# A change to a kernel

A Trainium2 kernel in raw Bass. Each change is traced through the code before it is run; then its result is given, and at the end why.

## The inputs

The reference program's inputs, by name, type and shape:

~~~text
L0_attn_x: float32 [16, 512, 256]
L0_attn_time_mix_k: float32 [1, 1, 256]
L0_attn_time_mix_v: float32 [1, 1, 256]
L0_attn_time_mix_r: float32 [1, 1, 256]
L0_attn_time_decay: float32 [16, 16]
L0_attn_time_first: float32 [16, 16]
L0_attn_Wk: float32 [256, 256]
L0_attn_Wv: float32 [256, 256]
L0_attn_Wr: float32 [256, 256]
L0_attn_Wo: float32 [256, 256]
L0_attn_ln_g: float32 [256]
L0_attn_ln_b: float32 [256]
L0_ffn_gate_weight: float32 [8, 256]
L0_ffn_w_gate: float32 [8, 128, 256]
L0_ffn_w_up: float32 [8, 128, 256]
L0_ffn_w_down: float32 [8, 256, 128]
L0_ffn_ws_gate: float32 [256, 256]
L0_ffn_ws_up: float32 [256, 256]
L0_ffn_ws_down: float32 [256, 256]
~~~

## The kernel

This version passes the check below. Parts that the changes do not touch are left out, as marked.

~~~python
from contextlib import ExitStack
import concourse.bass as bass
from concourse import mybir
F32 = mybir.dt.float32
F16 = mybir.dt.float16
U32 = mybir.dt.uint32
ALU = mybir.AluOpType
ACT = mybir.ActivationFunctionType
P = 128
EPS = 1e-5
TOPK = 2
ROUTE_SCALE = 2.5
W_SCALE = 256.0
W_UNSCALE = 1.0 / W_SCALE
STEPS = 20
HALF = STEPS // 2
def upto(s, per=1, part=0):
    i, off = s
    return i * per + (off * per + part + 1)
def residuals(phase, s, n_seq):
    i, off = s
    if phase == "A":
        return 2 if isinstance(i, int) and i + off == 0 else i * 4 + off * 4
    return min(4 * (i + off) + 6, 4 * n_seq) if isinstance(i, int) else i * 4 + (off * 4 + 6)
def step_tables(n_chunks, n_shared):
    pe_pre = {0: [("router_turn", 0, "A")], 11: [("router_turn", -1, "B")]}
    pe_mid = {2: [("scan_turn", -1)], 4: [("turn", -1, "o2")], 5: [("out_proj", -1)],
              7: [("turn", -1, "3")], 8: [("router", -1, "B")], 13: [("turn", 0, "2")],
              16: [("turn", 1, "1")], 18: [("router", 1, "A")], 0: [("r_proj", -1)]}
    pe_post = {17: [("kv_proj", 0, 0)], 18: [("kv_proj", 0, 1)]}
    act_pre = {0: [("router_turned", 0, "A")],
               11: [("router_turned", -1, "B")],
               18: [("k_copy", 0, 0)], 19: [("k_copy", 0, 1)]}
    act_post = {0: [("r_copy", -1, 0), ("r_copy", -1, 1)],
                2: [("o_copy", -1, 0), ("o_copy", -1, 1)],
                4: [("o_affine", -1, 0), ("o_affine", -1, 1), ("o_hi", -1, 0), ("o_hi", -1, 1)],
                7: [("x_hi", -1, "3", 0), ("x_hi", -1, "3", 1)],
                13: [("mix_in", 0, 0), ("mix_in", 0, 1)],
                15: [("mix_hi", 0, 0), ("mix_hi", 0, 1)],
                16: [("x_hi", 1, "1", 0), ("x_hi", 1, "1", 1), ("mix_hi", 0, 2), ("mix_hi", 0, 3)],
                18: [("mix_hi", 0, 4), ("mix_hi", 0, 5)]}
    dve_pre = {0: [("scan", -1, 1)], 1: [("receptance", -1)],
               3: [("stats", -1, "o")], 5: [("o_lo", -1, 0), ("o_lo", -1, 1)],
               6: [("stats", -1, "3")], 8: [("x_lo", -1, "3", 0), ("x_lo", -1, "3", 1)],
               10: [("combine", -1, "B")],
               12: [("stats", 0, "2")], 13: [("norm", 0, "2")], 14: [("shift_diff", 0)],
               15: [("mix", 0, 0), ("mix", 0, 1)], 16: [("mix", 0, 2), ("mix", 0, 3)],
               17: [("x_lo", 1, "1", 0), ("x_lo", 1, "1", 1), ("mix_lo", 0, 2), ("mix_lo", 0, 3)],
               18: [("kv", 0, 0), ("mix", 0, 4), ("mix", 0, 5)],
               19: [("kv", 0, 1), ("mix_lo", 0, 4), ("mix_lo", 0, 5)]}
    dve_post = {0: [("bonus", -1, 0), ("bonus", -1, 1)], 1: [("residual", -2, "B")],
                3: [("norm", -1, "o")], 5: [("out_residual", -1)], 6: [("norm", -1, "3")],
                8: [("top2", -1, "B")], 11: [("residual", 0, "A")],
                14: [("stats", 1, "1")], 15: [("norm", 1, "1")],
                16: [("mix_lo", 0, 0), ("mix_lo", 0, 1)],
                18: [("top2", 1, "A")], 19: [("combine", 1, "A"), ("scan", 0, 0)]}
    tables = {e: [] for e in ("pe", "act", "dve", "pool", "sp")}
    for k in range(STEPS):
        f, c = ("A", k) if k < HALF else ("B", k - HALF)
        seq = 0 if f == "A" else -1
        back = {n: (("A", k - n, 0) if k - n < HALF else ("B", k - n - HALF, -1)) if k >= n
                else ("B", HALF + k - n, -2) for n in (1, 2)}
        pe = pe_pre.get(k, []) + [("gate_up", seq, f, c)]
        if c >= n_shared:
            pe.append(("spread", seq, f, c))
        pe += pe_mid.get(k, []) + [("down", back[2][2], back[2][0], back[2][1])] + pe_post.get(k, [])
        tables["pe"].append(pe)
        last = (back[1][2], back[1][0], back[1][1])
        tables["act"].append([("hidden_hi", *last)] + act_pre.get(k, []) + [("silu", seq, f, c)]
                             + act_post.get(k, []))
        weigh = [("weigh", seq, f, c)] if c >= n_shared else []
        tables["dve"].append([("hidden_lo", *last)] + dve_pre.get(k, []) + [("gated", seq, f, c)]
                             + weigh + dve_post.get(k, []))
        tables["pool"].append({3: [("rstd", -1, "o")], 6: [("rstd", -1, "3")],
                               8: [("route_weights", -1, "B")], 12: [("rstd", 0, "2")],
                               14: [("rstd", 1, "1")], 18: [("route_weights", 1, "A")]}.get(k, []))
        tables["sp"].append({1: [("store", -2)], 11: [("load", 1)]}.get(k, []))
    return tables
def program(nc, x, w_chunks, w_attn, w_router, channels, out):
    NSEQ, T, C = x.shape
    NCH = w_chunks.shape[0]
    KC = C // P
    NT = T // P
    NE = w_router.shape[2]
    NSH = NCH - NE
    GU = 2 * KC * P
    assert NCH == HALF and T == 512 and C == 256
    MIX_K, MIX_V, MIX_R, DECAY, FIRST, LN_G, LN_B = range(7)
    WAHEAD = 3
    PHASE = {"1": "A", "3": "B"}
    tables = step_tables(NCH, NSH)
    FIRST_I, LOOP_I, END_I = -1, NSEQ - 1, NSEQ + 2
    prologue = [(i, k) for i in range(FIRST_I, 2) for k in range(STEPS) if (i, k) < (1, 2)]
    epilogue = [(i, k) for i in range(LOOP_I, END_I) for k in range(STEPS) if (i, k) >= (LOOP_I, 2)]
    def live(i, off):
        return not isinstance(i, int) or 0 <= i + off < NSEQ
    def walk(eng, table, do):
        def steps(i, k):
            for what, off, *args in table[k]:
                if live(i, off):
                    do[what]((i, off), *args)
        for i, k in prologue:
            steps(i, k)
        with eng.Fori(1, LOOP_I) as i:
            for k in range(2, STEPS):
                steps(i, k)
            for k in (0, 1):
                for what, off, *args in table[k]:
                    do[what]((i, off + 1), *args)
        for i, k in epilogue:
            steps(i, k)
    OUT_BANK, RING, SPREAD = 0, (2, 3, 4, 5), (6, 7)
    USES = {"gate_up": 2, "turn": 2, "scan_turn": 2, "out_proj": 2, "kv_proj": 2, "r_proj": 2,
            "router": 1}
    SPREADS = ("spread", "router_turn")
    banks = {}
    n_ring = n_spread = 0
    for k in [*range(2, STEPS), 0, 1]:
        for what, off, *args in tables["pe"][k]:
            for b in range(USES.get(what, 0)):
                banks[what, *args, b] = RING[n_ring % 4]
                n_ring += 1
            if what in SPREADS:
                banks[what, *args, 0] = SPREAD[n_spread % 2]
                n_spread += 1
    assert n_ring % 4 == 0 and n_spread % 2 == 0
    before, held = {}, {}
    for i in range(FIRST_I, END_I):
        for k in range(STEPS):
            for what, off, *args in tables["pe"][k]:
                if live(i, off):
                    for b in range(USES.get(what, 0) or (what in SPREADS)):
                        bank = banks[what, *args, b]
                        if bank in held:
                            t, s = held[bank]
                            before[what, *args, b, i + off] = (t, s - i - off)
                        held[bank] = ((what, *args, b), i + off)
    with ExitStack() as ctx:
        def sb(name, shape, dt=F32):
            return ctx.enter_context(nc.sbuf_tensor(name, shape, dt))
        def sem(name):
            return ctx.enter_context(nc.semaphore(name))
        ps = ctx.enter_context(nc.psum_tensor("ps", [P, 8, 512], F32))
# ... lines 144 to 156 left out
        def tile_at(n):
            return arena[:, (6 + 2 * n) * T:(8 + 2 * n) * T].rearrange("p (m t) -> p m t", m=KC)
        diff, k_sb, kv_sb, state, r_sb, o_aff = (tile_at(n) for n in range(6))
# ... lines 160 to 169 left out
        ones = sb("ones", [P, NT, TOPK])
        route_scale = sb("route_scale", [P, NT, TOPK])
        x0 = sb("x0", [P, NT, C])
        x1 = sb("x1", [P, NT, C])
        x2 = sb("x2", [P, NT, C])
        x3 = sb("x3", [P, NT, C])
        o_tok = sb("o_tok", [P, NT, C])
        LNS = ("1", "2", "o", "3")
        normed = {n: sb(f"normed{n}", [P, NT, C]) for n in ("1", "2", "3")} | {"o": o_tok}
        ln_in = {"1": x0, "2": x1, "o": o_tok, "3": x2}
        stat = {n: sb(f"stat{n}", [P, NT, 6]) for n in LNS}
        mean_var = {n: sb(f"mean_var{n}", [P, NT, 2]) for n in LNS}
        var_eps = {n: sb(f"var_eps{n}", [P, NT]) for n in LNS}
        rstd_t = {n: sb(f"rstd{n}", [P, NT]) for n in LNS}
        xh = {f: sb(f"xh{f}", [P, KC, T], F16) for f in "AB"}
        xl = {f: sb(f"xl{f}", [P, KC, T], F16) for f in "AB"}
        shifted = sb("shifted", [P, KC, T + 1])
# ... lines 187 to 190 left out
        silu_t = sb("silu_t", [P, 2, T])
        gated_t = sb("gated_t", [P, 2, T])
        hid = sb("hid", [P, 2, T])
        hid_h = sb("hid_h", [P, 4, T], F16)
        hid_l = sb("hid_l", [P, 4, T], F16)
        logits = {f: sb(f"logits{f}", [P, NT, NE]) for f in "AB"}
        best = {f: sb(f"best{f}", [P, NT, NE]) for f in "AB"}
        best_at = {f: sb(f"best_at{f}", [P, NT, NE], U32) for f in "AB"}
# ... lines 199 to 210 left out
        comb_t = {f: sb(f"comb_t{f}", [2 * NE, T], F16) for f in "AB"}
        w_in = [sem(f"w_in{c}") for c in range(NCH)]
        attn_in, router_in, chan_in = sem("attn_in"), sem("router_in"), sem("chan_in")
        x_in, stored = sem("x_in"), sem("stored")
        w_hi_done, w_split = sem("w_hi_done"), sem("w_split")
        const_set, consts = sem("const_set"), sem("consts")
        gate_done = {f: sem(f"gate_done{f}") for f in "AB"}
# ... lines 218 to 230 left out
        norm_done = {n: sem(f"norm_done{n}") for n in LNS}
# ... lines 232 to 249 left out
        comb_done = {f: sem(f"comb_done{f}") for f in "AB"}
        comb_turned = {f: sem(f"comb_turned{f}") for f in "AB"}
        comb_copied = {f: sem(f"comb_copied{f}") for f in "AB"}
        def own_wait(eng, signal, value):
            eng.wait_ge(consts, 4)
            eng.wait_ge(signal, value)
        def silu_before(s, f, c):
            i, off = s
            if c >= 2:
                return s, f, c - 2
            prev, other = ((i, off - 2), "B") if f == "A" else ((i, off + 1), "A")
            if live(i, prev[1]):
                return prev, other, c + NCH - 2
            return ((i, off - 1), f, c + NCH - 2) if live(i, off - 1) else (None, f, c)
        def released(task, s):
            what, *args, b = task
            if what == "gate_up":
                f, c = args
                return (silu_done, gated_done)[b][f], upto(s, NCH, c)
            if what == "turn":
                n = args[0]
                if n == "2":
                    return mix_in_done, upto(s, KC, b)
                if n == "o2":
                    return o_affine_done, upto(s, KC, b)
                return turned_lo[n], upto(s, KC, b)
            if what == "scan_turn":
                return o_copied, upto(s, 2, b)
            if what == "out_proj":
                return x2_done, upto(s, 2, b)
            if what == "kv_proj":
                return (k_copied, kv_done)[b], upto(s, KC, args[0])
            if what == "r_proj":
                return r_copied, upto(s, KC, b)
            if what == "router":
                return logits_out[args[0]], upto(s)
            if what == "spread":
                f, c = args
                return weigh_done[f], upto(s, NE, c - NSH)
            return comb_copied[args[0]], upto(s)
        block = ctx.enter_context(nc.Block())
        @block.sync
        def _(sp):
            x_tok = x.rearrange("s (j p) c -> s p j c", p=P)
            out_tok = out.rearrange("s (j p) c -> s p j c", p=P)
            def load_next(s):
                i, off = s
                if isinstance(i, int) and i + off == 0:
                    return
                sp.wait_ge(residual_done, residuals("A", (i, off - 1), NSEQ))
                sp.dma_start(x0[:], x_tok[i + off]).then_inc(x_in, 16)
            def store(s):
                i, off = s
                sp.wait_ge(residual_done, residuals("B", s, NSEQ))
                sp.dma_start(out_tok[i + off], x3[:]).then_inc(stored, 16)
            sp.dma_start(x0[:], x_tok[0]).then_inc(x_in, 16)
            sp.dma_start(r_stage[:], w_router).then_inc(router_in, 16)
            for c in range(0, NCH):
                sp.dma_start(w_stage[:, c, :], w_chunks[c]).then_inc(w_in[c], 16)
            sp.dma_start(a_stage, w_attn).then_inc(attn_in, 16)
            walk(sp, tables["sp"], {"load": load_next, "store": store})
            sp.wait_ge(stored, 16 * NSEQ)
        @block.gpsimd
        def _(pool):
# ... lines 314 to 371 left out
        @block.tensor
        def _(pe):
            def bank_free(s, *task_b):
                i, off = s
                seq = i + off if isinstance(i, int) else 7
                if (*task_b, seq) in before:
                    t, rel = before[(*task_b, seq)]
                    pe.wait_ge(*released(t, (i, off + rel)))
                return banks[task_b]
            def three(out_ap, hi_w, lo_w, hi_x, lo_x, first, last, lone):
                nc.tensor.matmul(out_ap, hi_w, hi_x, start=first, stop=False, skip_group_check=lone)
                nc.tensor.matmul(out_ap, lo_w, hi_x, start=False, stop=False, skip_group_check=lone)
                return nc.tensor.matmul(out_ap, hi_w, lo_x, start=False, stop=last,
                                        skip_group_check=lone)
# ... lines 386 to 404 left out
            def down(s, f, c):
                i, off = s
                pe.wait_ge(lo_done[f], upto(s, NCH, c))
                if c == 0 and not (f == "A" and isinstance(i, int) and i + off == 0):
                    if f == "A":
                        pe.wait_ge(residual_done, i * 4 + (off * 4 - 2))
                    else:
                        v = i * 4 + (off * 4 + 4)
                        pe.wait_ge(residual_done, min(v, 4 * NSEQ - 2) if isinstance(i, int) else v)
                b = ((0 if f == "A" else NCH) + c) % 4
                for j in range(NT):
                    tok = slice(j * P, (j + 1) * P)
                    half = ps[:, OUT_BANK + j // 2, (j % 2) * C:(j % 2 + 1) * C]
# ... lines 418 to 447 left out
            def first_attn(s):
                if isinstance(s[0], int) and sum(s) == 0:
                    pe.wait_ge(w_split, NCH + 2)
            def r_proj(s):
                pe.wait_ge(mix_lo_done, upto(s, 6, 5))
                for m in range(KC):
                    bank = bank_free(s, "r_proj", m)
                    project(bank, 2, m).then_inc(r_done, 1)
# ... lines 456 to 512 left out
        def _(act):
# ... lines 514 to 527 left out
            def silu(s, f, c):
# ... lines 529 to 532 left out
                last, lf, lc = silu_before(s, f, c)
                if last is not None:
                    act.wait_ge(gated_done[lf], upto(last, NCH, lc))
                nc.scalar.activation(silu_t[:, c % 2, :], ps[:, banks["gate_up", f, c, 0], :],
                                     ACT.Silu, scale=W_UNSCALE).then_inc(silu_done[f], 1)
            def hidden_hi(s, f, c):
                if c < NSH:
                    act.wait_ge(gated_done[f], upto(s, NCH, c))
                else:
                    act.wait_ge(weigh_done[f], upto(s, NE, c - NSH))
                b = ((0 if f == "A" else NCH) + c) % 4
                nc.scalar.copy(hid_h[:, b, :], hid[:, c % 2, :]).then_inc(hi_done[f], 1)
            def x_hi(s, n, m):
                act.wait_ge(turned[n], upto(s, KC, m))
                nc.scalar.copy(xh[PHASE[n]][:, m, :], ps[:, banks["turn", n, m], :])\
                    .then_inc(turned_hi[n], 1)
            def mix_in(s, m):
                act.wait_ge(turned["2"], upto(s, KC, m))
                nc.scalar.copy(shifted[:, m, 1:T + 1], ps[:, banks["turn", "2", m], :])\
                    .then_inc(mix_in_done, 1)
            def mix_hi(s, j):
                act.wait_ge(mix_done, upto(s, 6, j))
                nc.scalar.copy(mix_h[:, j, :], mix32[:, j, :]).then_inc(mix_hi_done, 1)
            def k_copy(s, m):
                act.wait_ge(k_done, upto(s, KC, m))
                nc.scalar.activation(k_sb[:, m, :], ps[:, banks["kv_proj", m, 0], :], ACT.Copy,
                                     scale=W_UNSCALE).then_inc(k_copied, 1)
            def r_copy(s, m):
                act.wait_ge(r_done, upto(s, KC, m))
                nc.scalar.activation(r_sb[:, m, :], ps[:, banks["r_proj", m], :], ACT.Copy,
                                     scale=W_UNSCALE).then_inc(r_copied, 1)
            def o_copy(s, b):
                act.wait_ge(scan_turned, upto(s, 2, b))
                nc.scalar.copy(o_tok[:, 2 * b:2 * b + 2, :],
                               ps[:, banks["scan_turn", b], :].rearrange("p (j c) -> p j c", j=2))\
                    .then_inc(o_copied, 1)
            def o_affine(s, m):
                act.wait_ge(turned["o2"], upto(s, KC, m))
                nc.scalar.activation(o_aff[:, m, :], ps[:, banks["turn", "o2", m], :], ACT.Identity,
                                     bias=chan[:, LN_B, m:m + 1], scale=chan[:, LN_G, m:m + 1])\
                    .then_inc(o_affine_done, 1)
            def o_hi(s, m):
                act.wait_ge(o_affine_done, upto(s, KC, m))
                nc.scalar.copy(oh[:, m, :], o_aff[:, m, :]).then_inc(o_hi_done, 1)
            def router_turned(s, f):
                act.wait_ge(comb_turned[f], upto(s))
                cells = ps[0:2 * NE, banks["router_turn", f, 0], :].bitcast(F16)
                nc.scalar.copy(comb_t[f][:], cells[:, 0:T]).then_inc(comb_copied[f], 1)
            act.wait_ge(consts, 1)
            nc.scalar.activation(silu_t[:, 1, 0:1], ident[:, 0:1], ACT.Silu)
# ... lines 583 to 590 left out
        def _(dve):
# ... lines 592 to 604 left out
            def gated(s, f, c):
                if f == "A" and isinstance(s[0], int) and sum(s) == 0:
                    if c + WAHEAD <= NCH:
                        split_weights(c + WAHEAD)
                dve.wait_ge(silu_done[f], upto(s, NCH, c))
                dve.wait_ge(up_done[f], upto(s, NCH, c))
                to = hid if c < NSH else gated_t
                v.scalar_tensor_tensor(out=to[:, c % 2, :], in0=ps[:, banks["gate_up", f, c, 1], :],
                                       scalar=W_UNSCALE, in1=silu_t[:, c % 2, :], op0=ALU.mult,
                                       op1=ALU.mult).then_inc(gated_done[f], 1)
            def weigh(s, f, c):
                dve.wait_ge(gated_done[f], upto(s, NCH, c))
                dve.wait_ge(spread_done[f], upto(s, NE, c - NSH))
                v.tensor_tensor(hid[:, c % 2, :], gated_t[:, c % 2, :],
                                ps[:, banks["spread", f, c, 0], :], ALU.mult)\
                    .then_inc(weigh_done[f], 1)
            def hidden_lo(s, f, c):
                dve.wait_ge(hi_done[f], upto(s, NCH, c))
                b = ((0 if f == "A" else NCH) + c) % 4
                v.tensor_tensor(hid_l[:, b, :], hid[:, c % 2, :], hid_h[:, b, :], ALU.subtract)\
                    .then_inc(lo_done[f], 1)
            def residual(s, f):
                i, off = s
                dve.wait_ge(down_done[f], upto(s, NCH, NCH - 1))
                if f == "B":
                    dve.wait_ge(x2_done, upto(s, 2, 1))
                    if not (isinstance(i, int) and i + off == 0):
                        dve.wait_ge(stored, i * 16 + off * 16)
                src, dst = (x0, x1) if f == "A" else (x2, x3)
                for b in range(2):
                    v.scalar_tensor_tensor(
                        out=dst[:, 2 * b:2 * b + 2, :].rearrange("p j c -> p (j c)"),
                        in0=ps[:, OUT_BANK + b, :], scalar=0.5 * W_UNSCALE,
                        in1=src[:, 2 * b:2 * b + 2, :].rearrange("p j c -> p (j c)"),
                        op0=ALU.mult, op1=ALU.add).then_inc(residual_done, 1)
            def stats(s, n):
                of_all = upto(s) if isinstance(s[0], int) else dve.to_reg(upto(s))
                if n == "1":
                    dve.wait_ge(x_in, upto(s, 16, 15))
                elif n == "2":
                    dve.wait_ge(residual_done, residuals("A", s, NSEQ))
                elif n == "o":
                    dve.wait_ge(o_copied, upto(s, 2, 1))
                else:
                    dve.wait_ge(x2_done, upto(s, 2, 1))
                for j in range(NT):
                    ins = v.bn_stats(out=stat[n][:, j, :], in_=ln_in[n][:, j, :])
                ins.then_inc(stats_done[n], 1)
                own_wait(dve, stats_done[n], of_all)
                for j in range(NT):
                    ins = v.bn_aggr(out=mean_var[n][:, j, :], in_=stat[n][:, j, :])
                ins.then_inc(moments_done[n], 1)
            def norm(s, n):
                dve.wait_ge(moments_done[n], upto(s))
                dve.wait_ge(rstd_done[n], upto(s))
                for j in range(NT):
                    ins = v.tensor_scalar(normed[n][:, j, :], ln_in[n][:, j, :],
                                          mean_var[n][:, j, 0:1], rstd_t[n][:, j:j + 1],
                                          ALU.subtract, ALU.mult)
                ins.then_inc(norm_done[n], 1)
            def x_lo(s, n, m):
                dve.wait_ge(turned_hi[n], upto(s, KC, m))
                v.tensor_tensor(xl[PHASE[n]][:, m, :], ps[:, banks["turn", n, m], :],
                                xh[PHASE[n]][:, m, :], ALU.subtract).then_inc(turned_lo[n], 1)
            def shift_diff(s):
                dve.wait_ge(mix_in_done, upto(s, KC, KC - 1))
                v.tensor_tensor(diff, shifted[:, :, 1:T + 1], shifted[:, :, 0:T], ALU.subtract)\
                    .then_inc(diff_done, 1)
# ... lines 673 to 679 left out
            def mix_lo(s, j):
                dve.wait_ge(mix_hi_done, upto(s, 6, j))
                v.tensor_tensor(mix_l[:, j, :], mix32[:, j, :], mix_h[:, j, :], ALU.subtract)\
                    .then_inc(mix_lo_done, 1)
            def kv(s, m):
                dve.wait_ge(k_copied, upto(s, KC, m))
                dve.wait_ge(v_done, upto(s, KC, m))
                v.scalar_tensor_tensor(out=kv_sb[:, m, :], in0=ps[:, banks["kv_proj", m, 1], :],
                                       scalar=W_UNSCALE, in1=k_sb[:, m, :], op0=ALU.mult,
                                       op1=ALU.mult).then_inc(kv_done, 1)
            def scan(s, m):
                dve.wait_ge(kv_done, upto(s, KC, m))
                v.tensor_tensor_scan(state[:, m, :], decay[:, m:m + 1].to_broadcast([P, T]),
                                     kv_sb[:, m, :], 0.0, ALU.mult, ALU.add).then_inc(scan_done, 1)
            def bonus(s, m):
                dve.wait_ge(scan_done, upto(s, KC, m))
                v.scalar_tensor_tensor(out=state[:, m, :], in0=kv_sb[:, m, :],
                                       scalar=chan[:, FIRST, m:m + 1], in1=state[:, m, :],
                                       op0=ALU.mult, op1=ALU.add).then_inc(bonus_done, 1)
            def receptance(s):
                dve.wait_ge(bonus_done, upto(s, KC, KC - 1))
                dve.wait_ge(r_copied, upto(s, KC, KC - 1))
                v.tensor_tensor(state, state, r_sb, ALU.mult).then_inc(mixed_done, 1)
            def o_lo(s, m):
                dve.wait_ge(o_hi_done, upto(s, KC, m))
                v.tensor_tensor(ol[:, m, :], o_aff[:, m, :], oh[:, m, :], ALU.subtract)\
                    .then_inc(o_lo_done, 1)
            def out_residual(s):
                for b in range(2):
                    dve.wait_ge(out_proj_done, upto(s, 2, b))
                    v.scalar_tensor_tensor(
                        out=x2[:, 2 * b:2 * b + 2, :].rearrange("p j c -> p (j c)"),
                        in0=ps[:, banks["out_proj", b], :], scalar=W_UNSCALE,
                        in1=x1[:, 2 * b:2 * b + 2, :].rearrange("p j c -> p (j c)"),
                        op0=ALU.mult, op1=ALU.add).then_inc(x2_done, 1)
            def top2(s, f):
                dve.wait_ge(router_done[f], upto(s))
                v.tensor_scalar(logits[f][:].rearrange("p j e -> p (j e)"),
                                ps[:, banks["router", f, 0], 0:NT * NE], W_UNSCALE, None, ALU.mult)\
                    .then_inc(logits_out[f], 1)
                own_wait(dve, logits_out[f], upto(s))
                for j in range(NT):
                    ins = v.max(out=best[f][:, j, :], in_=logits[f][:, j, :])
                ins.then_inc(max_done[f], 1)
                own_wait(dve, max_done[f], upto(s))
                for j in range(NT):
                    ins = v.max_index(out=best_at[f][:, j, :], in_max=best[f][:, j, :],
                                      in_values=logits[f][:, j, :])
                ins.then_inc(top2_done[f], 1)
# ... lines 729 to 757 left out
def kernel(**inputs):
# ... lines 759 to 762 left out
    C = a["L0_attn_x"].shape[-1]
    KC = C // P
    def lhs(w):
        return w.T.reshape(KC, P, -1).transpose(1, 0, 2)
# ... lines 767 to 785 left out
    args = [nc.dram_tensor(k, v.shape, mybir.dt.from_np(v.dtype), kind="ExternalInput").ap()
            for k, v in arrays.items()]
    out = nc.dram_tensor("out_0_dram", a["L0_attn_x"].shape, F32, kind="ExternalOutput").ap()
# ... lines 789 to 792 left out
~~~

## The check

Each version is built for the chip and then run in the instruction-level simulator with its race detector on. The run must end, and the outputs must be finite and agree with the reference within bounds. A version can fail by a data race, a semaphore race, a deadlock, NaN or inf, wrong values, a read of memory that it has not written, or a refusal by the build. The simulator fills memory that was never written with NaN and refuses most reads of bytes that still belong to an earlier tile.

## Change 1, to the kernel above

~~~diff
--- before.py
+++ after.py
@@ -23,44 +23,45 @@
         return 2 if isinstance(i, int) and i + off == 0 else i * 4 + off * 4
     return min(4 * (i + off) + 6, 4 * n_seq) if isinstance(i, int) else i * 4 + (off * 4 + 6)
 def step_tables(n_chunks, n_shared):
-    pe_pre = {0: [("router_turn", 0, "A")], 11: [("router_turn", -1, "B")]}
-    pe_mid = {2: [("scan_turn", -1)], 4: [("turn", -1, "o2")], 5: [("out_proj", -1)],
-              7: [("turn", -1, "3")], 8: [("router", -1, "B")], 13: [("turn", 0, "2")],
-              16: [("turn", 1, "1")], 18: [("router", 1, "A")], 0: [("r_proj", -1)]}
-    pe_post = {17: [("kv_proj", 0, 0)], 18: [("kv_proj", 0, 1)]}
-    act_pre = {0: [("router_turned", 0, "A")],
-               11: [("router_turned", -1, "B")],
-               18: [("k_copy", 0, 0)], 19: [("k_copy", 0, 1)]}
+    pe_mid = {0: [("r_proj", -1)], 2: [("scan_turn", -1)], 4: [("turn", -1, "o2")],
+              5: [("out_proj", -1)], 7: [("turn", -1, "3")], 8: [("router", -1, "B")],
+              10: [("turn", 1, "1")], 11: [("router_turn", -1, "B")], 12: [("router", 1, "A")],
+              16: [("router_turn", 1, "A")]}
+    pe_post = {13: [("turn", 0, "2")], 17: [("kv_proj", 0, 0)], 18: [("kv_proj", 0, 1)]}
+    act_pre = {18: [("k_copy", 0, 0)], 19: [("k_copy", 0, 1)]}
     act_post = {0: [("r_copy", -1, 0), ("r_copy", -1, 1)],
                 2: [("o_copy", -1, 0), ("o_copy", -1, 1)],
                 4: [("o_affine", -1, 0), ("o_affine", -1, 1), ("o_hi", -1, 0), ("o_hi", -1, 1)],
                 7: [("x_hi", -1, "3", 0), ("x_hi", -1, "3", 1)],
+                10: [("x_hi", 1, "1", 0), ("x_hi", 1, "1", 1)],
+                11: [("router_turned", -1, "B")],
                 13: [("mix_in", 0, 0), ("mix_in", 0, 1)],
                 15: [("mix_hi", 0, 0), ("mix_hi", 0, 1)],
-                16: [("x_hi", 1, "1", 0), ("x_hi", 1, "1", 1), ("mix_hi", 0, 2), ("mix_hi", 0, 3)],
+                16: [("router_turned", 1, "A"), ("mix_hi", 0, 2), ("mix_hi", 0, 3)],
                 18: [("mix_hi", 0, 4), ("mix_hi", 0, 5)]}
     dve_pre = {0: [("scan", -1, 1)], 1: [("receptance", -1)],
                3: [("stats", -1, "o")], 5: [("o_lo", -1, 0), ("o_lo", -1, 1)],
                6: [("stats", -1, "3")], 8: [("x_lo", -1, "3", 0), ("x_lo", -1, "3", 1)],
-               10: [("combine", -1, "B")],
+               10: [("combine", -1, "B")], 11: [("x_lo", 1, "1", 0), ("x_lo", 1, "1", 1)],
                12: [("stats", 0, "2")], 13: [("norm", 0, "2")], 14: [("shift_diff", 0)],
                15: [("mix", 0, 0), ("mix", 0, 1)], 16: [("mix", 0, 2), ("mix", 0, 3)],
-               17: [("x_lo", 1, "1", 0), ("x_lo", 1, "1", 1), ("mix_lo", 0, 2), ("mix_lo", 0, 3)],
+               17: [("mix_lo", 0, 2), ("mix_lo", 0, 3)],
                18: [("kv", 0, 0), ("mix", 0, 4), ("mix", 0, 5)],
                19: [("kv", 0, 1), ("mix_lo", 0, 4), ("mix_lo", 0, 5)]}
     dve_post = {0: [("bonus", -1, 0), ("bonus", -1, 1)], 1: [("residual", -2, "B")],
-                3: [("norm", -1, "o")], 5: [("out_residual", -1)], 6: [("norm", -1, "3")],
-                8: [("top2", -1, "B")], 11: [("residual", 0, "A")],
-                14: [("stats", 1, "1")], 15: [("norm", 1, "1")],
+                3: [("norm", -1, "o")], 4: [("stats", 1, "1")], 5: [("out_residual", -1)],
+                6: [("norm", -1, "3")], 7: [("norm", 1, "1")],
+                8: [("top2", -1, "B")], 11: [("residual", 0, "A")], 12: [("top2", 1, "A")],
+                14: [("combine", 1, "A")],
                 16: [("mix_lo", 0, 0), ("mix_lo", 0, 1)],
-                18: [("top2", 1, "A")], 19: [("combine", 1, "A"), ("scan", 0, 0)]}
+                19: [("scan", 0, 0)]}
     tables = {e: [] for e in ("pe", "act", "dve", "pool", "sp")}
     for k in range(STEPS):
         f, c = ("A", k) if k < HALF else ("B", k - HALF)
         seq = 0 if f == "A" else -1
         back = {n: (("A", k - n, 0) if k - n < HALF else ("B", k - n - HALF, -1)) if k >= n
                 else ("B", HALF + k - n, -2) for n in (1, 2)}
-        pe = pe_pre.get(k, []) + [("gate_up", seq, f, c)]
+        pe = [("gate_up", seq, f, c)]
         if c >= n_shared:
             pe.append(("spread", seq, f, c))
         pe += pe_mid.get(k, []) + [("down", back[2][2], back[2][0], back[2][1])] + pe_post.get(k, [])
@@ -71,10 +72,11 @@
         weigh = [("weigh", seq, f, c)] if c >= n_shared else []
         tables["dve"].append([("hidden_lo", *last)] + dve_pre.get(k, []) + [("gated", seq, f, c)]
                              + weigh + dve_post.get(k, []))
-        tables["pool"].append({3: [("rstd", -1, "o")], 6: [("rstd", -1, "3")],
-                               8: [("route_weights", -1, "B")], 12: [("rstd", 0, "2")],
-                               14: [("rstd", 1, "1")], 18: [("route_weights", 1, "A")]}.get(k, []))
-        tables["sp"].append({1: [("store", -2)], 11: [("load", 1)]}.get(k, []))
+        tables["pool"].append({3: [("rstd", -1, "o")], 4: [("rstd", 1, "1")], 6: [("rstd", -1, "3")],
+                               8: [("route_weights", -1, "B")], 12: [("rstd", 0, "2"),
+                               ("route_weights", 1, "A")]}.get(k, []))
+        tables["sp"].append({1: [("load_norm", 1), ("store", -2)],
+                             11: [("load", 1)]}.get(k, []))
     return tables
 def program(nc, x, w_chunks, w_attn, w_router, channels, out):
     NSEQ, T, C = x.shape
@@ -87,54 +89,86 @@
     assert NCH == HALF and T == 512 and C == 256
     MIX_K, MIX_V, MIX_R, DECAY, FIRST, LN_G, LN_B = range(7)
     WAHEAD = 3
+    HBUF = 5
+    assert NCH % HBUF == 0 and NCH % 2 == 0
     PHASE = {"1": "A", "3": "B"}
     tables = step_tables(NCH, NSH)
-    FIRST_I, LOOP_I, END_I = -1, NSEQ - 1, NSEQ + 2
-    prologue = [(i, k) for i in range(FIRST_I, 2) for k in range(STEPS) if (i, k) < (1, 2)]
-    epilogue = [(i, k) for i in range(LOOP_I, END_I) for k in range(STEPS) if (i, k) >= (LOOP_I, 2)]
+    KINDS = {"gate_up": "chunk", "spread": "chunk", "silu": "chunk", "gated": "chunk",
+             "weigh": "chunk", "hidden_hi": "hidden", "hidden_lo": "hidden", "down": "down",
+             "residual": "residual"}
+    START, STOP, LAST = 1, NSEQ - 2, NSEQ - 1
+    def kind(what, off):
+        return KINDS.get(what, "prep" if off == 1 else "chain")
+    ALL = ("chunk", "hidden", "down", "residual", "prep", "chain")
+    FFN = ("chunk", "hidden", "down")
+    REST = ("residual", "prep", "chain")
+    prologue = [(-1, k, ALL) for k in range(STEPS)] + [(0, k, ALL) for k in range(HALF)]
+    prologue += [(0, k, ("prep",)) for k in (10, 11, 12)]
+    prologue += [(0, 10, ("hidden",)), (1, 0, ("chunk",)), (0, 10, ("down", "chain"))]
+    prologue += [(0, k, ("prep",)) for k in (13, 14)]
+    prologue += [(1, 1, FFN), (0, 11, ("down", "residual", "chain"))]
+    prologue += [(0, k, ("prep",)) for k in range(15, STEPS)]
+    chain = [(0, k, ("residual", "chain")) for k in range(12, STEPS)]
+    chain += [(1, k, REST) for k in range(HALF)]
+    for c in range(2, HALF):
+        prologue.append((1, c, FFN))
+        prologue += chain[len(chain) * (c - 2) // (HALF - 2):len(chain) * (c - 1) // (HALF - 2)]
+    epilogue = [(STOP, k, ALL) for k in range(HALF, STEPS)] + [(LAST, k, ALL) for k in range(HALF)]
+    chain = [(LAST, k, REST) for k in range(HALF, STEPS)]
+    chain += [(LAST + 1, k, REST if k != 1 else ("prep", "chain")) for k in range(HALF)]
+    for c in range(HALF):
+        epilogue.append((LAST, HALF + c, FFN))
+        epilogue += chain[len(chain) * c // HALF:len(chain) * (c + 1) // HALF]
+    epilogue += [(LAST + 1, 0, ("hidden",)), (LAST + 1, 10, ALL), (LAST + 1, 0, ("down",)),
+                 (LAST + 1, 11, ALL), (LAST + 1, 1, ("down", "residual"))]
+    epilogue += [(LAST + 1, k, ALL) for k in range(12, STEPS)]
+    epilogue += [(LAST + 2, k, ALL) for k in range(2)]
+    loop = [(0, k) for k in range(HALF, STEPS)] + [(1, k) for k in range(HALF)]
     def live(i, off):
         return not isinstance(i, int) or 0 <= i + off < NSEQ
     def walk(eng, table, do):
-        def steps(i, k):
+        def steps(some):
+            for i, k, kinds in some:
+                for what, off, *args in table[k]:
+                    if live(i, off) and kind(what, off) in kinds:
+                        do[what]((i, off), *args)
+        steps(prologue)
+        with eng.Fori(START, STOP) as i:
+            for later, k in loop:
+                for what, off, *args in table[k]:
+                    do[what]((i, off + later), *args)
+        steps(epilogue)
+    def whole_stream(table):
+        order = prologue + [(i + later, k, ALL) for i in range(START, STOP) for later, k in loop]
+        for i, k, kinds in order + epilogue:
             for what, off, *args in table[k]:
-                if live(i, off):
-                    do[what]((i, off), *args)
-        for i, k in prologue:
-            steps(i, k)
-        with eng.Fori(1, LOOP_I) as i:
-            for k in range(2, STEPS):
-                steps(i, k)
-            for k in (0, 1):
-                for what, off, *args in table[k]:
-                    do[what]((i, off + 1), *args)
-        for i, k in epilogue:
-            steps(i, k)
+                if live(i, off) and kind(what, off) in kinds:
+                    yield what, i + off, args
     OUT_BANK, RING, SPREAD = 0, (2, 3, 4, 5), (6, 7)
     USES = {"gate_up": 2, "turn": 2, "scan_turn": 2, "out_proj": 2, "kv_proj": 2, "r_proj": 2,
             "router": 1}
     SPREADS = ("spread", "router_turn")
-    banks = {}
+    banks, before, held = {}, {}, {}
     n_ring = n_spread = 0
-    for k in [*range(2, STEPS), 0, 1]:
-        for what, off, *args in tables["pe"][k]:
-            for b in range(USES.get(what, 0)):
-                banks[what, *args, b] = RING[n_ring % 4]
+    for what, seq, args in whole_stream(tables["pe"]):
+        for b in range(USES.get(what, 0) or (what in SPREADS)):
+            if what in SPREADS:
+                bank = SPREAD[n_spread % 2]
+                n_spread += 1
+            else:
+                bank = RING[n_ring % 4]
                 n_ring += 1
-            if what in SPREADS:
-                banks[what, *args, 0] = SPREAD[n_spread % 2]
-                n_spread += 1
-    assert n_ring % 4 == 0 and n_spread % 2 == 0
-    before, held = {}, {}
-    for i in range(FIRST_I, END_I):
-        for k in range(STEPS):
-            for what, off, *args in tables["pe"][k]:
-                if live(i, off):
-                    for b in range(USES.get(what, 0) or (what in SPREADS)):
-                        bank = banks[what, *args, b]
-                        if bank in held:
-                            t, s = held[bank]
-                            before[what, *args, b, i + off] = (t, s - i - off)
-                        held[bank] = ((what, *args, b), i + off)
+            banks[what, *args, b, seq] = bank
+            if bank in held:
+                t, s = held[bank]
+                before[what, *args, b, seq] = (t, s - seq)
+            held[bank] = ((what, *args, b), seq)
+    IN_LOOP = NSEQ // 2
+    def at(s):
+        i, off = s
+        return i + off if isinstance(i, int) else IN_LOOP
+    def bank_of(s, *task_b):
+        return banks[*task_b, at(s)]
     with ExitStack() as ctx:
         def sb(name, shape, dt=F32):
             return ctx.enter_context(nc.sbuf_tensor(name, shape, dt))
@@ -170,13 +204,14 @@
         ones = sb("ones", [P, NT, TOPK])
         route_scale = sb("route_scale", [P, NT, TOPK])
         x0 = sb("x0", [P, NT, C])
+        x_norm = sb("x_norm", [P, NT, C])
         x1 = sb("x1", [P, NT, C])
         x2 = sb("x2", [P, NT, C])
         x3 = sb("x3", [P, NT, C])
         o_tok = sb("o_tok", [P, NT, C])
         LNS = ("1", "2", "o", "3")
         normed = {n: sb(f"normed{n}", [P, NT, C]) for n in ("1", "2", "3")} | {"o": o_tok}
-        ln_in = {"1": x0, "2": x1, "o": o_tok, "3": x2}
+        ln_in = {"1": x_norm, "2": x1, "o": o_tok, "3": x2}
         stat = {n: sb(f"stat{n}", [P, NT, 6]) for n in LNS}
         mean_var = {n: sb(f"mean_var{n}", [P, NT, 2]) for n in LNS}
         var_eps = {n: sb(f"var_eps{n}", [P, NT]) for n in LNS}
@@ -191,8 +226,8 @@
         silu_t = sb("silu_t", [P, 2, T])
         gated_t = sb("gated_t", [P, 2, T])
         hid = sb("hid", [P, 2, T])
-        hid_h = sb("hid_h", [P, 4, T], F16)
-        hid_l = sb("hid_l", [P, 4, T], F16)
+        hid_h = sb("hid_h", [P, HBUF, T], F16)
+        hid_l = sb("hid_l", [P, HBUF, T], F16)
         logits = {f: sb(f"logits{f}", [P, NT, NE]) for f in "AB"}
         best = {f: sb(f"best{f}", [P, NT, NE]) for f in "AB"}
         best_at = {f: sb(f"best_at{f}", [P, NT, NE], U32) for f in "AB"}
@@ -211,7 +246,7 @@
         comb_t = {f: sb(f"comb_t{f}", [2 * NE, T], F16) for f in "AB"}
         w_in = [sem(f"w_in{c}") for c in range(NCH)]
         attn_in, router_in, chan_in = sem("attn_in"), sem("router_in"), sem("chan_in")
-        x_in, stored = sem("x_in"), sem("stored")
+        x_in, x_norm_in, stored = sem("x_in"), sem("x_norm_in"), sem("stored")
         w_hi_done, w_split = sem("w_hi_done"), sem("w_split")
         const_set, consts = sem("const_set"), sem("consts")
         gate_done = {f: sem(f"gate_done{f}") for f in "AB"}
@@ -302,12 +337,19 @@
                 i, off = s
                 sp.wait_ge(residual_done, residuals("B", s, NSEQ))
                 sp.dma_start(out_tok[i + off], x3[:]).then_inc(stored, 16)
-            sp.dma_start(x0[:], x_tok[0]).then_inc(x_in, 16)
+            def load_norm(s):
+                i, off = s
+                if isinstance(i, int) and i + off == 0:
+                    return
+                sp.wait_ge(norm_done["1"], i + off)
+                sp.dma_start(x_norm[:], x_tok[i + off]).then_inc(x_norm_in, 16)
+            sp.dma_start(x_norm[:], x_tok[0]).then_inc(x_norm_in, 16)
             sp.dma_start(r_stage[:], w_router).then_inc(router_in, 16)
             for c in range(0, NCH):
                 sp.dma_start(w_stage[:, c, :], w_chunks[c]).then_inc(w_in[c], 16)
+            sp.dma_start(x0[:], x_tok[0]).then_inc(x_in, 16)
             sp.dma_start(a_stage, w_attn).then_inc(attn_in, 16)
-            walk(sp, tables["sp"], {"load": load_next, "store": store})
+            walk(sp, tables["sp"], {"load": load_next, "load_norm": load_norm, "store": store})
             sp.wait_ge(stored, 16 * NSEQ)
         @block.gpsimd
         def _(pool):
@@ -372,12 +414,10 @@
         @block.tensor
         def _(pe):
             def bank_free(s, *task_b):
-                i, off = s
-                seq = i + off if isinstance(i, int) else 7
-                if (*task_b, seq) in before:
-                    t, rel = before[(*task_b, seq)]
-                    pe.wait_ge(*released(t, (i, off + rel)))
-                return banks[task_b]
+                if (*task_b, at(s)) in before:
+                    task, rel = before[(*task_b, at(s))]
+                    pe.wait_ge(*released(task, (s[0], s[1] + rel)))
+                return bank_of(s, *task_b)
             def three(out_ap, hi_w, lo_w, hi_x, lo_x, first, last, lone):
                 nc.tensor.matmul(out_ap, hi_w, hi_x, start=first, stop=False, skip_group_check=lone)
                 nc.tensor.matmul(out_ap, lo_w, hi_x, start=False, stop=False, skip_group_check=lone)
@@ -411,7 +451,7 @@
                     else:
                         v = i * 4 + (off * 4 + 4)
                         pe.wait_ge(residual_done, min(v, 4 * NSEQ - 2) if isinstance(i, int) else v)
-                b = ((0 if f == "A" else NCH) + c) % 4
+                b = c % HBUF
                 for j in range(NT):
                     tok = slice(j * P, (j + 1) * P)
                     half = ps[:, OUT_BANK + j // 2, (j % 2) * C:(j % 2 + 1) * C]
@@ -533,42 +573,42 @@
                 last, lf, lc = silu_before(s, f, c)
                 if last is not None:
                     act.wait_ge(gated_done[lf], upto(last, NCH, lc))
-                nc.scalar.activation(silu_t[:, c % 2, :], ps[:, banks["gate_up", f, c, 0], :],
+                nc.scalar.activation(silu_t[:, c % 2, :], ps[:, bank_of(s, "gate_up", f, c, 0), :],
                                      ACT.Silu, scale=W_UNSCALE).then_inc(silu_done[f], 1)
             def hidden_hi(s, f, c):
                 if c < NSH:
                     act.wait_ge(gated_done[f], upto(s, NCH, c))
                 else:
                     act.wait_ge(weigh_done[f], upto(s, NE, c - NSH))
-                b = ((0 if f == "A" else NCH) + c) % 4
+                b = c % HBUF
                 nc.scalar.copy(hid_h[:, b, :], hid[:, c % 2, :]).then_inc(hi_done[f], 1)
             def x_hi(s, n, m):
                 act.wait_ge(turned[n], upto(s, KC, m))
-                nc.scalar.copy(xh[PHASE[n]][:, m, :], ps[:, banks["turn", n, m], :])\
+                nc.scalar.copy(xh[PHASE[n]][:, m, :], ps[:, bank_of(s, "turn", n, m), :])\
                     .then_inc(turned_hi[n], 1)
             def mix_in(s, m):
                 act.wait_ge(turned["2"], upto(s, KC, m))
-                nc.scalar.copy(shifted[:, m, 1:T + 1], ps[:, banks["turn", "2", m], :])\
+                nc.scalar.copy(shifted[:, m, 1:T + 1], ps[:, bank_of(s, "turn", "2", m), :])\
                     .then_inc(mix_in_done, 1)
             def mix_hi(s, j):
                 act.wait_ge(mix_done, upto(s, 6, j))
                 nc.scalar.copy(mix_h[:, j, :], mix32[:, j, :]).then_inc(mix_hi_done, 1)
             def k_copy(s, m):
                 act.wait_ge(k_done, upto(s, KC, m))
-                nc.scalar.activation(k_sb[:, m, :], ps[:, banks["kv_proj", m, 0], :], ACT.Copy,
+                nc.scalar.activation(k_sb[:, m, :], ps[:, bank_of(s, "kv_proj", m, 0), :], ACT.Copy,
                                      scale=W_UNSCALE).then_inc(k_copied, 1)
             def r_copy(s, m):
                 act.wait_ge(r_done, upto(s, KC, m))
-                nc.scalar.activation(r_sb[:, m, :], ps[:, banks["r_proj", m], :], ACT.Copy,
+                nc.scalar.activation(r_sb[:, m, :], ps[:, bank_of(s, "r_proj", m), :], ACT.Copy,
                                      scale=W_UNSCALE).then_inc(r_copied, 1)
             def o_copy(s, b):
                 act.wait_ge(scan_turned, upto(s, 2, b))
                 nc.scalar.copy(o_tok[:, 2 * b:2 * b + 2, :],
-                               ps[:, banks["scan_turn", b], :].rearrange("p (j c) -> p j c", j=2))\
+                               ps[:, bank_of(s, "scan_turn", b), :].rearrange("p (j c) -> p j c", j=2))\
                     .then_inc(o_copied, 1)
             def o_affine(s, m):
                 act.wait_ge(turned["o2"], upto(s, KC, m))
-                nc.scalar.activation(o_aff[:, m, :], ps[:, banks["turn", "o2", m], :], ACT.Identity,
+                nc.scalar.activation(o_aff[:, m, :], ps[:, bank_of(s, "turn", "o2", m), :], ACT.Identity,
                                      bias=chan[:, LN_B, m:m + 1], scale=chan[:, LN_G, m:m + 1])\
                     .then_inc(o_affine_done, 1)
             def o_hi(s, m):
@@ -576,7 +616,7 @@
                 nc.scalar.copy(oh[:, m, :], o_aff[:, m, :]).then_inc(o_hi_done, 1)
             def router_turned(s, f):
                 act.wait_ge(comb_turned[f], upto(s))
-                cells = ps[0:2 * NE, banks["router_turn", f, 0], :].bitcast(F16)
+                cells = ps[0:2 * NE, bank_of(s, "router_turn", f, 0), :].bitcast(F16)
                 nc.scalar.copy(comb_t[f][:], cells[:, 0:T]).then_inc(comb_copied[f], 1)
             act.wait_ge(consts, 1)
             nc.scalar.activation(silu_t[:, 1, 0:1], ident[:, 0:1], ACT.Silu)
@@ -609,24 +649,26 @@
                 dve.wait_ge(silu_done[f], upto(s, NCH, c))
                 dve.wait_ge(up_done[f], upto(s, NCH, c))
                 to = hid if c < NSH else gated_t
-                v.scalar_tensor_tensor(out=to[:, c % 2, :], in0=ps[:, banks["gate_up", f, c, 1], :],
+                v.scalar_tensor_tensor(out=to[:, c % 2, :], in0=ps[:, bank_of(s, "gate_up", f, c, 1), :],
                                        scalar=W_UNSCALE, in1=silu_t[:, c % 2, :], op0=ALU.mult,
                                        op1=ALU.mult).then_inc(gated_done[f], 1)
             def weigh(s, f, c):
                 dve.wait_ge(gated_done[f], upto(s, NCH, c))
                 dve.wait_ge(spread_done[f], upto(s, NE, c - NSH))
                 v.tensor_tensor(hid[:, c % 2, :], gated_t[:, c % 2, :],
-                                ps[:, banks["spread", f, c, 0], :], ALU.mult)\
+                                ps[:, bank_of(s, "spread", f, c, 0), :], ALU.mult)\
                     .then_inc(weigh_done[f], 1)
             def hidden_lo(s, f, c):
                 dve.wait_ge(hi_done[f], upto(s, NCH, c))
-                b = ((0 if f == "A" else NCH) + c) % 4
+                b = c % HBUF
                 v.tensor_tensor(hid_l[:, b, :], hid[:, c % 2, :], hid_h[:, b, :], ALU.subtract)\
                     .then_inc(lo_done[f], 1)
             def residual(s, f):
                 i, off = s
                 dve.wait_ge(down_done[f], upto(s, NCH, NCH - 1))
-                if f == "B":
+                if f == "A":
+                    dve.wait_ge(x_in, upto(s, 16, 15))
+                else:
                     dve.wait_ge(x2_done, upto(s, 2, 1))
                     if not (isinstance(i, int) and i + off == 0):
                         dve.wait_ge(stored, i * 16 + off * 16)
@@ -640,7 +682,7 @@
             def stats(s, n):
                 of_all = upto(s) if isinstance(s[0], int) else dve.to_reg(upto(s))
                 if n == "1":
-                    dve.wait_ge(x_in, upto(s, 16, 15))
+                    dve.wait_ge(x_norm_in, upto(s, 16, 15))
                 elif n == "2":
                     dve.wait_ge(residual_done, residuals("A", s, NSEQ))
                 elif n == "o":
@@ -664,7 +706,7 @@
                 ins.then_inc(norm_done[n], 1)
             def x_lo(s, n, m):
                 dve.wait_ge(turned_hi[n], upto(s, KC, m))
-                v.tensor_tensor(xl[PHASE[n]][:, m, :], ps[:, banks["turn", n, m], :],
+                v.tensor_tensor(xl[PHASE[n]][:, m, :], ps[:, bank_of(s, "turn", n, m), :],
                                 xh[PHASE[n]][:, m, :], ALU.subtract).then_inc(turned_lo[n], 1)
             def shift_diff(s):
                 dve.wait_ge(mix_in_done, upto(s, KC, KC - 1))
@@ -684,7 +726,7 @@
             def kv(s, m):
                 dve.wait_ge(k_copied, upto(s, KC, m))
                 dve.wait_ge(v_done, upto(s, KC, m))
-                v.scalar_tensor_tensor(out=kv_sb[:, m, :], in0=ps[:, banks["kv_proj", m, 1], :],
+                v.scalar_tensor_tensor(out=kv_sb[:, m, :], in0=ps[:, bank_of(s, "kv_proj", m, 1), :],
                                        scalar=W_UNSCALE, in1=k_sb[:, m, :], op0=ALU.mult,
                                        op1=ALU.mult).then_inc(kv_done, 1)
             def scan(s, m):
@@ -709,13 +751,13 @@
                     dve.wait_ge(out_proj_done, upto(s, 2, b))
                     v.scalar_tensor_tensor(
                         out=x2[:, 2 * b:2 * b + 2, :].rearrange("p j c -> p (j c)"),
-                        in0=ps[:, banks["out_proj", b], :], scalar=W_UNSCALE,
+                        in0=ps[:, bank_of(s, "out_proj", b), :], scalar=W_UNSCALE,
                         in1=x1[:, 2 * b:2 * b + 2, :].rearrange("p j c -> p (j c)"),
                         op0=ALU.mult, op1=ALU.add).then_inc(x2_done, 1)
             def top2(s, f):
                 dve.wait_ge(router_done[f], upto(s))
                 v.tensor_scalar(logits[f][:].rearrange("p j e -> p (j e)"),
-                                ps[:, banks["router", f, 0], 0:NT * NE], W_UNSCALE, None, ALU.mult)\
+                                ps[:, bank_of(s, "router", f, 0), 0:NT * NE], W_UNSCALE, None, ALU.mult)\
                     .then_inc(logits_out[f], 1)
                 own_wait(dve, logits_out[f], upto(s))
                 for j in range(NT):
~~~

### Trace

1. Inventory, in diff order.
   - `step_tables`: turn "1", its x_hi/x_lo, router A, router_turn A, top2 A and combine A move to k=10..16, stats/norm "1" to k=4 and 7. `pe_pre` goes. Pool and SP tables follow, and SP gains `load_norm`.
   - `program` head: `HBUF = 5`, `KINDS`, and new prologue, loop and epilogue orders with kind filters. The loop is now k=10..19, then 0..9.
   - Banks: keyed by sequence through `whole_stream`; `bank_of` uses `IN_LOOP` inside the loop. The assert on the ring and spread use counts goes.
   - Buffers and semaphores: `x_norm`, `x_norm_in`, and five-slot `hid_h`/`hid_l`.
   - SP: `load_norm`, with x0's first load placed later. `bank_free`, `down`, and the ACT and DVE readers use `bank_of` and `c % HBUF`. Residual A waits `x_in`; stats "1" waits `x_norm_in`.
   - Partly unseen: turn, gate_up, down, spread, router, router_turn, combine, rstd, route_weights, silu.

2. Are loop banks the same each trip once the assert is gone? Ring uses per trip: gate_up 40, four turns 8, scan_turn 2, out_proj 2, kv_proj 4, r_proj 2, routers 2. The sum is 60, a multiple of 4. Spread uses are 2·NE + 2, which is even. Banks therefore repeat.

3. Does the first trip (i=1) wait for the right holder? The prologue's last chain slice is entries 15..17: (1,7), (1,8), (1,9). Its ring tail is gate_up A9 (2), turn "3" (2), router B. The steady tail is gate_up A8 (2), router B, gate_up A9 (2).
   - B0 half 0 waits for `gated_done` A8 while its bank held A9's second half. DVE runs gated A9 before x_lo "3" in its queue, and the Trainium skill's PSUM page calls VectorE's queue strict FIFO. The B0 input must come from that x_lo, although gate_up's input wait is unseen.
   - B0 half 1 waits, by the steady rule, on router B, which is `logits_out["B"]` of sequence 0. That wait also covers turn "1" half 1, which lands in the router's bank two uses later.
   - The first trip has no printed bank fault.

4. Can a bank be filled in the prologue and read in the loop under another number? The cut is at k=9/10. turn "3" (k=7) is read at 7 and 8, router B at 8, and gate_up A9 at 9. No PSUM reader crosses the cut.

5. `x_norm`: the first load is `x_tok[0]`, and stats "1" waits 16(s+1) on `x_norm_in`. `load_norm` waits `norm_done["1"] >= s`, so norm of s-1 has finished reading. x0's reload waits residual A of the previous sequence, and residual A waits `x_in`. Both buffers are written before being read.

6. Five hidden slots: chunk n reuses the slot of chunk n-5. Hidden n waits for gated n, which waits gate_up n; PE issued down n-5 several steps earlier, and matmuls complete in program order. In the prologue, `(0, 10, hidden)` precedes `(1, 0, chunk)`, so A9 leaves `hid[:, 1]` before sequence 1's A1 writes it. This closes.

7. Residual order is A0=2, A1=4, B0=6, A2=8. Epilogue: A of LAST, then B of LAST-1, then B of LAST. `down`'s 4s-2, 4s+4 and the minimum 4·NSEQ-2 agree.

8. Could the epilogue stall at (LAST,11), where residual A of LAST is queued on DVE before `(LAST, 11, FFN)`? It needs down A9. PE reaches it after router_turn B and gate_up B1. combine B is at (LAST,10), ahead of the residual on DVE, and B1's banks last held gate_up A9, whose readers have run. hidden_lo A9 is in `(LAST, 10, FFN)`. No cycle appears in the printed lines.

9. Does the epilogue chain run ahead of buffers the remaining B chunks need? The chain has 20 entries, and chunk c is followed by entries 2c and 2c+1. Entries 0..9 are (LAST,10..19), entries 10..19 are (LAST+1,0..9).
   - c=7: `(LAST,17,FFN)`, then (LAST+1,4), (LAST+1,5).
   - c=8: `(LAST,18,FFN)`, then (LAST+1,6), (LAST+1,7).
   - c=9: `(LAST,19,FFN)`, then (LAST+1,8), (LAST+1,9).

   At (LAST+1,7) are `("turn", -1, "3")` and `("x_hi", -1, "3", m)`, for sequence LAST, which is live. x_hi writes `xh["B"]`, one buffer `[P, KC, T]` with no sequence index. Chunk B9 of sequence LAST-1 comes only afterwards, in `(LAST,19,FFN)`.

10. Does anything hold x_hi back from that buffer? Its only printed wait is `act.wait_ge(turned[n], upto(s, KC, m))`. In the steady loop that sufficed: turn "3" at k=7 stood after gate_up B9 on PE. Here PE issues turn "3" of LAST, then gate_up B9 of LAST-1.
    - The ring wait for B9: four uses back are the two halves of gate_up B8, giving `silu_done` and `gated_done` of B8. Both were reached before x_hi and say nothing about it.
    - gate_up's own lines are unseen, but the B phase's split input is `xh["B"]`/`xl["B"]`, selected by `PHASE`, and a wait for sequence LAST-1's input is already met.
    - ACT's write of `xh["B"]` and PE's read of it for B9 are therefore unordered. Even the late read would mix LAST's high half into LAST-1.

11. Remaining places. x2 is also one buffer. `out_residual` of LAST sits at (LAST+1,5), after c=7. The (LAST+1,1) chain entry omits "residual", so residual B of LAST-1 runs only at `(LAST+1, 1, ("down", "residual"))`, after all ten chunks. It adds `x2` with `src = x2`, which by then holds LAST. Its `x2_done` wait passes early. Between the two, DVE runs stats "3" of LAST at (LAST+1,6), which waits `x2_done` for that write, so this is not a second race but certain wrong values in output LAST-1.

12. Weighing: two faults, both in the epilogue. The unordered write of `xh["B"]` beside gate_up B9 is met while the simulator runs with its race detector. The x2 overwrite would show only when outputs are compared. The forecast is a data race on `xh["B"]`, with wrong values as the alternative if that read happened to be ordered by an unseen line.

Verdict before the run: it fails with a data race (chance of passing: 4 in 100).

### Result

The version failed with a data race.

~~~text
RaceCondition: Single-core race (core 0)
WRITE(xhB) without proper synchronization with prior op READ(xhB) which is PE instruction #10115, but this WRITE is only synchronized with PE instructions through #10103.
Prior Instruction I-3199 :  PE Matmult out=[dt.float32@ps_set+2048:[[4096, 128], [1, 512]]] in=[dt.float16@xhB_set:[[1024, 128], [1, 512]], dt.float16@w_lo_set+7040:[[7680, 128], [1, 128]]] start_tensor_calc=False stop_tensor_calc=False tile_size=(128, 128) tile_position=(0, 0) 
Current Instruction I-4233 : ACT TensorCopy wait:S[turned3]>=31 out=[dt.float16@xhB_set:[[1024, 128], [1, 512]]] in=[dt.float32@ps_set+2560:[[4096, 128], [1, 512]]]  update:S[turned_hi3]++1
~~~

## Trying a fix

Steps 9 and 10 found it: `turned3>=31` is sequence 15, half 0; PE #10115, at `w_lo` offset 7040 = 9·768 + 128, is chunk B9 of sequence 14. The repair must put `out_residual` and turn "3" of LAST behind LAST-1's chunks and residual, which also cures step 11's `x2` overwrite.

~~~diff
--- before.py
+++ after.py
@@ -116,11 +116,11 @@
     epilogue = [(STOP, k, ALL) for k in range(HALF, STEPS)] + [(LAST, k, ALL) for k in range(HALF)]
     chain = [(LAST, k, REST) for k in range(HALF, STEPS)]
-    chain += [(LAST + 1, k, REST if k != 1 else ("prep", "chain")) for k in range(HALF)]
+    chain += [(LAST + 1, k, REST if k != 1 else ("prep", "chain")) for k in range(5)]
     for c in range(HALF):
         epilogue.append((LAST, HALF + c, FFN))
         epilogue += chain[len(chain) * c // HALF:len(chain) * (c + 1) // HALF]
-    epilogue += [(LAST + 1, 0, ("hidden",)), (LAST + 1, 10, ALL), (LAST + 1, 0, ("down",)),
-                 (LAST + 1, 11, ALL), (LAST + 1, 1, ("down", "residual"))]
-    epilogue += [(LAST + 1, k, ALL) for k in range(12, STEPS)]
+    epilogue += [(LAST + 1, 0, ("hidden", "down")), (LAST + 1, 1, ("down", "residual"))]
+    epilogue += [(LAST + 1, k, REST) for k in range(5, HALF)]
+    epilogue += [(LAST + 1, k, ALL) for k in range(HALF, STEPS)]
     epilogue += [(LAST + 2, k, ALL) for k in range(2)]
     loop = [(0, k) for k in range(HALF, STEPS)] + [(1, k) for k in range(HALF)]
~~~

PE now issues B9 of sequence 14 before turn "3" of 15, so `turned3` covers its reads; DVE reads old `x2` before `out_residual`. The 15 chain entries keep their order, and router_turn B still precedes spread B2. Bank waits are recomputed from the new order, and for the re-ordered entries each release lies in an earlier entry. The risk is an unseen wait that the new spacing upsets, or wrong values that the race hid; passing is likely. Chance of passing: 85 in 100.

The patched version passed the check.

The run confirms that the patched order passes, in the simulator and not on a chip. It cures the `xh["B"]` race and the `x2` overwrite, though no run tested either edit alone. "chunk B9" is likely: the `w_lo` layout is not printed. "must" is too strong for both instructions: second buffers for `x2` and for `xh["B"]` and `xl["B"]` would serve too. It gives up the overlap of LAST's B0 and B1 with LAST-1's last downs.

## Why change 1 failed

The rule is the message's: a write needs synchronization with the prior read. In the kernel before the change, and in the loop, B9 at k=19 preceded turn "3" at k=7 on PE, so `turned` covered the read; the PSUM page says matmuls complete in program order. A chip is exposed too: the overview page calls unsynced concurrent access to the same memory a real hazard. Wrong values there: not run.

The trace in hindsight. The forecast of the trace was right. Step 4's last sentence is too broad: residual A at k=11 reads `OUT_BANK`, into which downs A0 to A7 were issued before the cut; those bank numbers are fixed, so the step's answer stands. Steps 9 and 10 decided it. Step 10 rested on unseen gate_up lines for the `xh["B"]` read; the message confirms that buffer and those engines. Step 3 likewise leaned on gate_up's unseen input wait.

The counts in steps 2 (60 ring uses), 3 (entries 15..17) and 7 hold on recount. Step 11's second fault follows from the code, but the failing run stopped before it, so its wrong values were not run. The patched version lacks it: entry (LAST+1,5) now follows `(LAST + 1, 1, ("down", "residual"))`.

To carry over. When the order of a pipeline is changed, check each single-copy buffer. A writer's wait may cover the old reader only because the instruction it waits for comes after that reader on the reader's engine. That order must still hold, or something else must order the write after the read.
